# A change to a kernel

A Trainium2 kernel in Tile. Each change is traced through the code before it is run; then its result is given, and at the end why.

## The inputs

From the reference program:

~~~python
kernel_name = 'mk_adj_preln_d1_adj_768_5037e4'
def setup_inputs(seed: int = 0):
    np.random.seed(seed)
    _w = jnp.asarray
    def _rec_inputs():
        import jax
        import jax.numpy as jnp
        _gk = jax.random.key(seed)
        x = -0.001003 + 1 * jax.random.normal(jax.random.fold_in(_gk, 1), (64, 256, 768), jnp.float32)
        _a = jax.random.bernoulli(jax.random.fold_in(_gk, 2), 0.015625, (64, 256, 256))
        adj = _a.astype(jnp.int32)
        return x, adj
    x, adj = _rec_inputs()
    def _L0_gnn_setup():
        import jax, jax.numpy as jnp
        import numpy as np
        B, L, H = (8, 256, 768)
        R = 128
        NUM_REL = 80
        NUM_BASE = NUM_REL // 2
        key = jax.random.key(seed)
        ks = jax.random.split(key, 12)
        s = 0.02
        E = jax.random.normal(ks[3], (NUM_REL, R), jnp.float32) * s
        E = E.at[0].set(0.0)
        return {'hidden_states': jax.random.normal(ks[0], (B, L, H), jnp.float32), 'heads': jax.random.randint(ks[1], (B, L, L), 0, 2), 'rels': jax.random.randint(ks[2], (B, L, L), 0, NUM_BASE), 'E': E, 'Wadj': jax.random.normal(ks[4], (H, H), jnp.float32) * s, 'badj': jnp.zeros((H,), jnp.float32), 'Wrev': jax.random.normal(ks[5], (H, H), jnp.float32) * s, 'brev': jnp.zeros((H,), jnp.float32), 'Wself': jax.random.normal(ks[6], (H, H), jnp.float32) * s, 'bself': jnp.zeros((H,), jnp.float32), 'Wr': jax.random.normal(ks[7], (H, R), jnp.float32) * s, 'br': jnp.zeros((H,), jnp.float32), 'Wrr': jax.random.normal(ks[8], (H, R), jnp.float32) * s, 'brr': jnp.zeros((H,), jnp.float32)}
    _L0_gnn_all = _L0_gnn_setup()
    _L0_gnn_in = {k: v for k, v in _L0_gnn_all.items() if k in ('E', 'Wadj', 'badj', 'Wrev', 'brev', 'Wself', 'bself', 'Wr', 'br', 'Wrr', 'brr', )}
    del _L0_gnn_all
    return {
        "x": x,
        "adj": adj,
        "L0_gnn_E": _L0_gnn_in["E"],
        "L0_gnn_Wadj": _L0_gnn_in["Wadj"],
        "L0_gnn_badj": _L0_gnn_in["badj"],
        "L0_gnn_Wrev": _L0_gnn_in["Wrev"],
        "L0_gnn_brev": _L0_gnn_in["brev"],
        "L0_gnn_Wself": _L0_gnn_in["Wself"],
        "L0_gnn_bself": _L0_gnn_in["bself"],
        "L0_gnn_Wr": _L0_gnn_in["Wr"],
        "L0_gnn_br": _L0_gnn_in["br"],
        "L0_gnn_Wrr": _L0_gnn_in["Wrr"],
        "L0_gnn_brr": _L0_gnn_in["brr"],
    }
~~~

## The kernel

This version passes the check below.

~~~python
from contextlib import ExitStack
import concourse.bass as bass
import concourse.tile as tile
from concourse import mybir
from concourse.bass import ts
from concourse.masks import make_identity
from concourse._compat import with_exitstack
F32 = mybir.dt.float32
F32R = mybir.dt.float32r
BF16 = mybir.dt.bfloat16
I32 = mybir.dt.int32
AF = mybir.ActivationFunctionType
ALU = mybir.AluOpType
AX = mybir.AxisListType
P = 128
EPS = 1e-5
MEAN, RSTD, RDEG, RRDEG = 8, 9, 10, 11
PRODUCTS = {
    11: ("a1", "-12 +22 +10"),
    10: ("b2-a1", "+22 -11"),
    3: ("a1+b1", "+12 -02 -11"),
    2: ("a2+b2", "+21 -01 -22"),
    5: ("b0+b1", "-10"),
    9: ("a0+a2", "-20"),
    7: ("a1+a2", "+22"),
    8: ("a1+b0+b1", "+10 -02"),
    6: ("a0+a2+b2", "+20 -01"),
    15: ("b1+b2", "+11"),
    14: ("a0+a1+b0+b1", "+02"),
    12: ("a0+a2+b0+b2", "+01"),
    4: ("b2", "+21 -11 -20"),
    13: ("a0", "+00 -02 -20"),
    1: ("b0", "+00 -01 -10"),
}
LEFT = {
    "b2-a1": ("b2", ALU.subtract, "a1", "t1"),
    "a1+b1": ("a1", ALU.add, "b1", "t2"),
    "a2+b2": ("a2", ALU.add, "b2", "t0"),
    "b0+b1": ("b0", ALU.add, "b1", "t1"),
    "a1+a2": ("a1", ALU.add, "a2", "t2"),
    "a0+a2": ("a0", ALU.add, "a2", "a2"),
    "a1+b0+b1": ("a1", ALU.add, "b0+b1", "a1"),
    "a0+a2+b2": ("a0", ALU.add, "a2+b2", "a2+b2"),
    "b1+b2": ("b1", ALU.add, "b2", "b1"),
    "a0+a1+b0+b1": ("a0", ALU.add, "a1+b0+b1", "a1+b0+b1"),
    "a0+a2+b0+b2": ("b0", ALU.add, "a0+a2+b2", "a0+a2+b2"),
}
AHEAD = ("b2-a1", "a1+b1", "a2+b2")
ROWS = ((0, 1, None), (1, 2, None), (0, 2, None), (0, 0, 2), (1, 1, None), (1, 0, 1))
ORDER = (
    (11, "w", None, ((-1, 0, 2),), ()),
    (10, "z", None, ((1, 1, 2),), ()),
    (3, "w", 1, ((1, 1, 2),), ("b0+b1",)),
    (2, "z", 0, ((1, 0, 1),), ("a1+a2",)),
    (5, "y", None, ((-1, 1, 0),), ("a0+a2",)),
    (9, "x", None, ((-1, 0, 0),), ("a1+b0+b1", "a0+a2+b2")),
    (7, "v", None, ((1, 0, 1, 2),), ("b1+b2",)),
    (8, "y", None, ((-1, 1, 2),), ()),
    (6, "x", None, ((-1, 0, 1),), ("a0+a1+b0+b1",)),
    (15, "u", None, ((1, 1, 1, 2),), ("a0+a2+b0+b2",)),
    (14, "y", 2, ((1, 0, 2),), ()),
    (12, "x", 4, ((1, 1, 1),), ()),
    (4, "t", None, ((-1, 0, 1), (1, 1, 1)), ()),
    (13, "y", 3, ((1, 0, 0),), ()),
    (1, "x", 5, ((1, 1, 0),), ()),
)
@with_exitstack
def kernel_body(
    ctx: ExitStack,
    tc: tile.TileContext,
    x: bass.AP,
    x_t: bass.AP,
    adj: bass.AP,
    e_t: bass.AP,
    wadj_t: bass.AP,
    wrev_t: bass.AP,
    wself_t: bass.AP,
    wr_t: bass.AP,
    wrr_t: bass.AP,
    bias: bass.AP,
    out: bass.AP,
):
    nc = tc.nc
    B, L, H = x.shape
    NREL = e_t.shape[1]
    NBASE = NREL // 2
    C = L // P
    F = H // P
    HO = H // 2
    NB = H // 3
    NROW = 5
    x_v = x.rearrange("b (c p) d -> b p c d", p=P)
    xt_v = x_t.rearrange("b (f p) i -> b p f i", p=P)
    adj_v = adj.rearrange("b (c p) s j -> b p c s j", p=P)
    out_v = out.rearrange("b (c p) d -> b p c d", p=P)
    const = ctx.enter_context(tc.tile_pool(name="const", bufs=1))
    ident = const.tile([P, P], F32, name="ident")
    make_identity(nc, ident)
    ones = const.tile([P, 1], F32, name="ones")
    nc.vector.memset(ones, 1.0)
    half = const.tile([P, C], F32, name="half")
    nc.vector.memset(half, -0.5)
    others = const.tile([P, B], F32, name="others")
    flag = const.tile([1, 1], I32, name="flag")
    def main_path(main: ExitStack):
        pool1 = main.enter_context(tc.tile_pool(name="pool1", bufs=1))
        pool2 = main.enter_context(tc.tile_pool(name="pool2", bufs=2))
        pool3 = main.enter_context(tc.tile_pool(name="pool3", bufs=3))
        dram = main.enter_context(tc.tile_pool(name="dram", bufs=3, space=bass.MemoryType.DRAM))
        ps2 = main.enter_context(tc.tile_pool(name="ps2", bufs=2, space=bass.MemoryType.PSUM))
        ps1 = main.enter_context(tc.tile_pool(name="ps1", bufs=1, space=bass.MemoryType.PSUM))
        W = {n: pool1.tile([P, F, NB], F32, name=f"w{n}") for n in PRODUCTS}
        rows = pool1.tile([P, len(ROWS), NB], F32R, name="rows")
        tok = [pool1.tile([P, C, NROW], F32, name=f"tok{i}") for i in range(2)]
        cols = [pool1.tile([P, C, 64], F32, name=f"cols{i}") for i in range(2)]
        def load_weights():
            for n, (_, right) in PRODUCTS.items():
                k, o = int(right[1]), int(right[2])
                v = (wadj_t, wrev_t, wself_t)[k].rearrange("(f p) o -> p f o", p=P)
                nc.scalar.dma_start(W[n], v[:, :, ts(o, NB)])
        single = {right[1:]: n for n, (_, right) in PRODUCTS.items() if len(right) == 3}
        turned = set()
        def turn(n):
            if PRODUCTS[n][1][0] == "-" and n not in turned:
                nc.scalar.activation(W[n], W[n], AF.Copy, scale=-1.0)
                turned.add(n)
        def combine_weights(n):
            first, *others = PRODUCTS[n][1].split()
            if not others:
                turn(n)
            for k, other in enumerate(others):
                m = single[other[1:]]
                turn(m)
                if other[0] == PRODUCTS[m][1][0]:
                    if first[0] == "-" and k == 0:
                        nc.vector.tensor_sub(W[n], W[m], W[n])
                    else:
                        nc.vector.tensor_add(W[n], W[n], W[m])
                else:
                    assert first[0] == "+" or k > 0
                    nc.vector.tensor_sub(W[n], W[n], W[m])
        R = {}
        def load_rows():
            R["eT"] = pool1.tile([P, NREL], F32, name="eT")
            nc.sync.dma_start(R["eT"], e_t)
            R["wr"] = [pool1.tile([P, H], F32, tag=f"t{k}", name=f"wr{k}") for k in range(2)]
            nc.sync.dma_start(R["wr"][0], wr_t)
            nc.sync.dma_start(R["wr"][1], wrr_t)
            brow = R["brow"] = pool3.tile([P, H], F32, tag="x", name="brow")
            nc.gpsimd.memset(brow, 0.0)
            pick = R["pick"] = pool1.tile([P, 2, P], F32, tag="t2", name="pick")
            nc.gpsimd.memset(pick, 0.0)
            R["full"] = pool2.tile([P, len(ROWS), NB], F32, tag="X", name="rows_full")
            nc.gpsimd.memset(R["full"], 0.0)
            for q in range(4):
                nc.sync.dma_start(brow[q * 32 : q * 32 + NROW, :], bias)
        def prepare_rows():
            eT, wr, brow, pick, full = (R[n] for n in ("eT", "wr", "brow", "pick", "full"))
            for k, at in ((0, 1), (1, NBASE + 1)):
                to = pick[:, k, :].rearrange("p (q r) -> p q r", q=4)[:, :, 3 + k]
                nc.vector.tensor_copy(to, eT[:, at : at + 1].to_broadcast([P, 4]))
            for n in range(2):
                pr = ps2.tile([P, 512], F32, tag="pa", name=f"pr{n}")
                for k in range(2):
                    nc.tensor.matmul(pr[:, :HO], pick[:, k, :], wr[k][:, ts(n, HO)], start=(k == 0), stop=(k == 1))
                nc.vector.tensor_add(brow[:, ts(n, HO)], brow[:, ts(n, HO)], pr[:, :HO])
            hi = pool1.tile([P, len(ROWS), NB], F32R, tag="hx", name="rows_hi")
            for c in range(C):
                at = slice(c * 64, (c + 1) * 64)
                for k, (of, plus, minus) in enumerate(ROWS):
                    if of == c and minus is None:
                        nc.vector.tensor_copy(full[at, k, :], brow[at, ts(plus, NB)])
                    elif of == c:
                        nc.vector.tensor_sub(full[at, k, :], brow[at, ts(plus, NB)], brow[at, ts(minus, NB)])
            nc.scalar.activation(hi, full, AF.Copy)
            nc.vector.tensor_sub(rows, full, hi.bitcast(F32))
            for q in (0, 2):
                at = slice(q * 32, (q + 1) * 32)
                nc.scalar.activation(rows[at], hi[at].bitcast(F32), AF.Copy)
        S = [{} for _ in range(B)]
        def load(b):
            s = S[b]
            s["x"] = pool3.tile([P, C, H], F32, tag="x", name=f"x_{b}")
            nc.sync.dma_start(s["x"], x_v[b])
            s["adj"] = pool1.tile([P, C, 2, L], I32, tag="adj", name=f"adj_{b}")
            nc.sync.dma_start(s["adj"], adj_v[b])
            s["xT"] = pool1.tile([P, F, L], F32, tag="xT", name=f"xT_{b}")
            nc.sync.dma_start(s["xT"], xt_v[b])
        def degrees(b):
            s = S[b]
            s["a"] = pool2.tile([P, C, 2, L], F32R, tag="a", name=f"a_{b}")
            for c in range(C):
                for k in range(2):
                    nc.scalar.activation(
                        s["a"][:, c, k, :], s["adj"][:, c, k, :], AF.Copy, accum_out=tok[b % 2][:, c, 4 - k : 5 - k]
                    )
        def statistics(b):
            s = S[b]
            t, v = tok[b % 2], cols[b % 2]
            stats = pool2.tile([P, C, 2, 6], F32, tag="stats", name=f"stats_{b}")
            for c in range(C):
                for n in range(2):
                    nc.vector.bn_stats(stats[:, c, n, :], s["x"][:, c, ts(n, HO)])
                nc.vector.bn_aggr(v[:, c, MEAN : RSTD + 1], stats[:, c, :, :])
            nc.vector.tensor_scalar(v[:, :, RSTD], v[:, :, RSTD], EPS, None, op0=ALU.add)
            nc.gpsimd.tensor_tensor(v[:, :, RSTD], v[:, :, RSTD], half, op=ALU.pow)
            junk = pool1.tile([P, C, L], BF16, tag="junk", name=f"junk_{b}")
            a = s["adj"][:, :, 1, :]
            nc.vector.scalar_tensor_tensor(
                junk, a, 1.0, a, op0=ALU.is_equal, op1=ALU.not_equal, accum_out=others[:, b : b + 1]
            )
            nc.vector.tensor_scalar(t[:, :, 0:2], t[:, :, 3:5], 0.0, None, op0=ALU.is_gt)
            nc.vector.tensor_scalar(v[:, :, RDEG : RRDEG + 1], t[:, :, 3:5], 1.0, None, op0=ALU.max)
            nc.vector.reciprocal(v[:, :, RDEG : RRDEG + 1], v[:, :, RDEG : RRDEG + 1])
            to = v.rearrange("p c (k r) -> p c k r", k=2)[:, :, :, :NROW]
            nc.vector.tensor_copy(to, t.unsqueeze(2).to_broadcast([P, C, 2, NROW]))
        def spread(b):
            s = S[b]
            v = cols[b % 2]
            pt = ps1.tile([P, P], F32, tag="pt", name=f"pt_{b}")
            nc.tensor.transpose(pt, v.rearrange("p c k -> p (c k)"), ident)
            s["tokT"] = pool3.tile([P, P], F32R, tag="tokT", name=f"tokT_{b}")
            nc.scalar.activation(s["tokT"], pt, AF.Copy)
            line = pool2.tile([P, P], F32, tag="line", name=f"line_{b}")
            nc.scalar.activation(line, pt, AF.Copy)
            d = dram.tile([4, C, P], F32, tag="d", name=f"d_{b}")
            for c in range(C):
                nc.sync.dma_start(d[:, c, :], line[c * 64 + MEAN : c * 64 + RRDEG + 1, :])
            s["row"] = pool1.tile([P, 4, L], F32, tag="row", name=f"row_{b}")
            nc.sync.dma_start(
                s["row"].rearrange("p k i -> p (k i)"), d.rearrange("k c p -> (k c p)").partition_broadcast(P)
            )
        def normalise(b):
            s = S[b]
            v = cols[b % 2]
            s["hi"] = pool1.tile([P, C, H], F32R, tag="hl0", name=f"hi_{b}")
            s["lo"] = pool1.tile([P, C, H], F32R, tag="hl1", name=f"lo_{b}")
            hx = pool1.tile([P, C, H], F32, tag="hx", name=f"hx_{b}")
            for c in range(C):
                rstd = v[:, c, RSTD : RSTD + 1]
                nc.vector.tensor_scalar(
                    hx[:, c, :], s["x"][:, c, :], v[:, c, MEAN : MEAN + 1], 0.0, op0=ALU.subtract, op1=ALU.max
                )
                nc.scalar.activation(s["hi"][:, c, :], hx[:, c, :], AF.Copy, scale=rstd)
                nc.vector.scalar_tensor_tensor(
                    s["lo"][:, c, :], hx[:, c, :], rstd, s["hi"][:, c, :].bitcast(F32), op0=ALU.mult, op1=ALU.subtract
                )
        def new_left(b):
            S[b]["X"] = pool2.tile([P, F, 3, L], F32, tag="X", name=f"X_{b}")
        def self_features(b):
            s = S[b]
            xT, row = s["xT"], s["row"]
            for k, op in ((0, ALU.subtract), (1, ALU.mult)):
                nc.gpsimd.tensor_tensor(xT, xT, row[:, k : k + 1, :].to_broadcast([P, F, L]), op=op)
            nc.scalar.activation(s["X"][:, :, 2, :], xT, AF.Relu)
        def aggregate(b, f):
            s = S[b]
            pa = ps2.tile([P, 512], F32, tag="pa", name=f"pa_{b}_{f}")
            k = 0
            for c in range(C):
                for part in ("hi", "lo"):
                    nc.tensor.matmul(
                        pa, s[part][:, c, ts(f, P)], s["a"][:, c, :, :].rearrange("p s i -> p (s i)"),
                        start=(k == 0), stop=(k == 2 * C - 1),
                    )
                    k += 1
            nc.vector.tensor_mul(
                s["X"][:, f, 0:2, :].rearrange("p s i -> p (s i)"), pa, s["row"][:, 2:4, :].rearrange("p s i -> p (s i)")
            )
        def left_blocks(b):
            X = S[b]["X"]
            S[b]["L"] = {f"{'ab'[c]}{k}": X[:, :, k, ts(c, P)] for c in range(C) for k in range(3)}
        def combine_left(b, name):
            x, op, y, home = LEFT[name]
            L = S[b]["L"]
            if home in L:
                L[name] = L[home]
            else:
                L[name] = pool1.tile([P, F, P], F32, tag=home, name=f"{name}_{b}")
            nc.gpsimd.tensor_tensor(L[name], L[x], L[y], op=op)
        def product(b, n, ps, start, row=None):
            l = S[b]["L"][PRODUCTS[n][0]]
            for f in range(F):
                nc.tensor.matmul(
                    ps, l[:, f, :], W[n][:, f, :], start=(start and f == 0), stop=(row is None and f == F - 1),
                    skip_group_check=not start,
                )
            if row is not None:
                nc.tensor.matmul(ps, S[b]["tokT"], rows[:, row, :], start=False, stop=True, skip_group_check=not start)
        def add_out(b, ps, sign, c, n, many=1):
            o = S[b]["x"][:, c, n * NB : (n + many) * NB]
            if many > 1:
                o = o.rearrange("p (k n) -> p k n", k=many)
                ps = ps.unsqueeze(1).to_broadcast([P, many, NB])
            if sign > 0:
                nc.vector.tensor_add(o, o, ps)
            else:
                nc.vector.tensor_sub(o, o, ps)
        def flag_others():
            total = pool1.tile([P, 1], F32, name="total")
            nc.vector.tensor_reduce(total, others, AX.X, ALU.add)
            pf = ps1.tile([P, P], F32, tag="pt", name="pf")
            nc.tensor.matmul(pf[:1, :1], total, ones[:, :1], start=True, stop=True)
            nc.vector.tensor_copy(flag, pf[:1, :1])
        def start():
            load(0)
            load_rows()
            degrees(0)
            load_weights()
            statistics(0)
            spread(0)
            normalise(0)
            load(1)
            new_left(0)
            self_features(0)
            for f in range(F):
                aggregate(0, f)
            left_blocks(0)
            for name in AHEAD:
                combine_left(0, name)
            combine_weights(ORDER[0][0])
            prepare_rows()
            for k in (1, 2):
                combine_weights(ORDER[k][0])
            degrees(1)
            statistics(1)
            spread(1)
            normalise(1)
        def step(t):
            M, A, N = t, t + 1, t + 2
            has_a, has_n = A < B, N < B
            if has_n:
                load(N)
            if has_a:
                new_left(A)
            banks = {}
            for k, (n, bank, row, reads, needs) in enumerate(ORDER):
                for name in needs:
                    combine_left(M, name)
                if t == 0 and k + 3 < len(ORDER):
                    combine_weights(ORDER[k + 3][0])
                start = bank not in banks
                if start:
                    pool, tag = (ps1, bank) if bank in ("x", "y") else (ps2, "q")
                    banks[bank] = pool.tile([P, 512], F32, tag=tag, name=f"{bank}_{M}")[:, :NB]
                product(M, n, banks[bank], start, row)
                for read in reads:
                    add_out(M, banks[bank], *read)
                if has_a and k in (1, 2, 3, 4, 5, 6):
                    aggregate(A, k - 1)
                if has_a and k == 5:
                    self_features(A)
                if has_n and k == 6:
                    degrees(N)
                    statistics(N)
                if has_n and k == 9:
                    spread(N)
                if has_n and k == 11:
                    normalise(N)
                if t == B - 1 and k == 2:
                    flag_others()
                if k == 13:
                    nc.sync.dma_start(out_v[M][:, 0, :], S[M]["x"][:, 0, :])
            if has_a:
                left_blocks(A)
                for name in AHEAD:
                    combine_left(A, name)
            nc.sync.dma_start(out_v[M][:, 1, :], S[M]["x"][:, 1, :])
        for i in range(2):
            nc.vector.memset(tok[i], 1.0)
            nc.vector.memset(cols[i], 0.0)
        start()
        for t in range(B):
            step(t)
    def general_path(sub: ExitStack):
        pool1 = sub.enter_context(tc.tile_pool(name="g1", bufs=1))
        psum = sub.enter_context(tc.tile_pool(name="gp", bufs=2, space=bass.MemoryType.PSUM))
        w_sb = [pool1.tile([P, F, H], F32, name=f"g_w{i}") for i in range(3)]
        for t, src in zip(w_sb, (wadj_t, wrev_t, wself_t)):
            nc.sync.dma_start(t, src.rearrange("(f p) o -> p f o", p=P))
        brow = pool1.tile([NROW, H], F32, name="g_brow")
        nc.sync.dma_start(brow, bias)
        eT = pool1.tile([P, NREL], F32, name="g_eT")
        nc.sync.dma_start(eT, e_t)
        wide = pool1.tile([P, P], F32, name="g_ones")
        nc.vector.memset(wide, 1.0)
        ew = pool1.tile([NREL, 2, H], F32, name="g_ew")
        for s, src in enumerate((wr_t, wrr_t)):
            w = pool1.tile([P, H], F32, name=f"g_wr{s}")
            nc.sync.dma_start(w, src)
            for n in range(2):
                pe = psum.tile([P, 512], F32, tag="po", name=f"g_pe{s}{n}")
                nc.tensor.matmul(pe[:NREL, :HO], eT, w[:, ts(n, HO)], start=True, stop=True)
                nc.vector.tensor_copy(ew[:, s, ts(n, HO)], pe[:NREL, :HO])
        with tc.For_i(0, B, 1) as b:
            x_sb = pool1.tile([P, C, H], F32, name="g_x")
            nc.sync.dma_start(x_sb, x_v[b])
            adj_sb = pool1.tile([P, C, 2, L], I32, name="g_adj")
            nc.sync.dma_start(adj_sb, adj_v[b])
            val = pool1.tile([P, C, 2, L], F32, name="g_val")
            nc.vector.tensor_copy(val, adj_sb)
            stats = pool1.tile([P, C, 2, 6], F32, name="g_stats")
            mv = pool1.tile([P, C, 2], F32, name="g_mv")
            h = pool1.tile([P, C, H], F32, name="g_h")
            for c in range(C):
                for n in range(2):
                    nc.vector.bn_stats(stats[:, c, n, :], x_sb[:, c, ts(n, HO)])
                nc.vector.bn_aggr(mv[:, c, :], stats[:, c, :, :])
            nc.vector.tensor_scalar(mv[:, :, 1], mv[:, :, 1], EPS, None, op0=ALU.add)
            nc.gpsimd.tensor_tensor(mv[:, :, 1], mv[:, :, 1], half, op=ALU.pow)
            for c in range(C):
                nc.vector.tensor_scalar(
                    h[:, c, :], x_sb[:, c, :], mv[:, c, 0:1], 0.0, op0=ALU.subtract, op1=ALU.max
                )
                nc.vector.tensor_scalar(h[:, c, :], h[:, c, :], mv[:, c, 1:2], None, op0=ALU.mult)
            tok = pool1.tile([P, C, NROW], F32, name="g_tok")
            nc.vector.memset(tok, 1.0)
            for k in range(2):
                nc.vector.tensor_reduce(tok[:, :, 4 - k], val[:, :, k, :], AX.X, ALU.add)
            nc.vector.tensor_scalar(tok[:, :, 0:2], tok[:, :, 3:5], 0.0, None, op0=ALU.is_gt)
            nc.vector.scalar_tensor_tensor(
                tok[:, :, 0:2], tok[:, :, 3:5], 0.0, tok[:, :, 0:2], op0=ALU.min, op1=ALU.add
            )
            tokT = pool1.tile([NROW, L], F32, name="g_tokT")
            for c in range(C):
                pt = psum.tile([P, 512], F32, tag="pt", name=f"g_pt{c}")
                nc.tensor.transpose(pt[:NROW, :P], tok[:, c, :], ident)
                nc.vector.tensor_copy(tokT[:, ts(c, P)], pt[:NROW, :P])
            pd = psum.tile([P, 512], F32, tag="pt", name="g_pd")
            for c in range(C):
                nc.tensor.matmul(
                    pd, wide, val[:, c].rearrange("p s i -> p (s i)"), start=(c == 0), stop=(c == C - 1)
                )
            rdeg = pool1.tile([P, 2 * L], F32, name="g_rdeg")
            nc.vector.tensor_scalar(rdeg, pd, 0.0, None, op0=ALU.is_le)
            nc.vector.scalar_tensor_tensor(rdeg, pd, 0.0, rdeg, op0=ALU.max, op1=ALU.add)
            nc.vector.reciprocal(rdeg, rdeg)
            left = pool1.tile([P, F, 3, L], F32, name="g_left")
            for f in range(F):
                pa = psum.tile([P, 512], F32, tag="pt", name=f"g_pa{f}")
                for c in range(C):
                    nc.tensor.matmul(
                        pa, h[:, c, ts(f, P)], val[:, c].rearrange("p s i -> p (s i)"),
                        start=(c == 0), stop=(c == C - 1),
                    )
                nc.vector.tensor_mul(left[:, f, 0:2, :].rearrange("p s i -> p (s i)"), pa, rdeg)
                ph = psum.tile([P, 512], F32, tag="po", name=f"g_ph{f}")
                for c in range(C):
                    nc.tensor.transpose(ph[:, ts(c, P)], h[:, c, ts(f, P)], ident)
                nc.vector.tensor_copy(left[:, f, 2, :], ph[:, :L])
            junk = pool1.tile([P, L], F32, name="g_junk")
            idx = pool1.tile([P, C, 2, L], F32, name="g_idx")
            for c in range(C):
                fwd, ifwd = val[:, c, 1, :], idx[:, c, 1, :]
                rev, irev = val[:, c, 0, :], idx[:, c, 0, :]
                nc.vector.tensor_scalar(ifwd, fwd, 0.0, float(NREL), op0=ALU.is_lt, op1=ALU.mult)
                nc.vector.tensor_add(ifwd, ifwd, fwd)
                nc.vector.tensor_scalar(ifwd, ifwd, 0.0, float(NREL - 1), op0=ALU.max, op1=ALU.min)
                nc.vector.tensor_scalar(irev, rev, float(NBASE), float(NREL - 1), op0=ALU.add, op1=ALU.min)
                nc.vector.scalar_tensor_tensor(irev, rev, 0.0, irev, op0=ALU.is_gt, op1=ALU.mult)
            sums = pool1.tile([P, NREL], F32, name="g_sums")
            sumsT = pool1.tile([NREL, 2, L], F32, name="g_sumsT")
            for s in range(2):
                for c in range(C):
                    for k in range(NREL):
                        nc.vector.scalar_tensor_tensor(
                            junk, idx[:, c, 1 - s, :], float(k), val[:, c, 1 - s, :], op0=ALU.is_equal, op1=ALU.mult,
                            accum_out=sums[:, k : k + 1],
                        )
                    ps = psum.tile([P, 512], F32, tag="pt", name=f"g_ps{s}{c}")
                    nc.tensor.transpose(ps[:NREL, :P], sums, ident)
                    nc.vector.tensor_copy(sumsT[:, s, ts(c, P)], ps[:NREL, :P])
            for c in range(C):
                for n in range(2):
                    terms = [(tokT[:, ts(c, P)], brow)]
                    terms += [(sumsT[:, s, ts(c, P)], ew[:, s, :]) for s in range(2)]
                    terms += [(left[:, f, s, ts(c, P)], w_sb[s][:, f, :]) for f in range(F) for s in range(3)]
                    po = psum.tile([P, 512], F32, tag="po", name=f"g_po{c}{n}")
                    for k, (lhsT, w) in enumerate(terms):
                        nc.tensor.matmul(
                            po[:, :HO], lhsT, w[:, ts(n, HO)], start=(k == 0), stop=(k == len(terms) - 1)
                        )
                    o = x_sb[:, c, ts(n, HO)]
                    nc.vector.tensor_add(o, po[:, :HO], o)
            nc.sync.dma_start(out_v[b], x_sb)
    with ExitStack() as main:
        with tc.manual_schedule():
            main_path(main)
    any_other = nc.values_load(flag[0:1, 0:1])
    with tc.If(any_other > 0), ExitStack() as sub:
        general_path(sub)
_PRE = "L0_gnn_"
_TRANSPOSED = ("E", "Wadj", "Wrev", "Wself", "Wr", "Wrr")
_ROWS = ("badj", "brev", "bself", "br", "brr")
def kernel(**inputs):
    import numpy as _np
    import concourse.bacc as _bacc
    import concourse.tile as _tile
    from concourse import mybir as _mybir
    from concourse.bass_utils import run_bass_kernel_spmd as _run
    x, adj = _np.asarray(inputs["x"]), _np.asarray(inputs["adj"])
    given = {
        "x": x,
        "x_t": x.transpose(0, 2, 1),
        "adj": _np.stack([adj.transpose(0, 2, 1), adj], axis=2),
        **{n: _np.asarray(inputs[_PRE + n]).T for n in _TRANSPOSED},
        "bias": _np.stack([_np.asarray(inputs[_PRE + n]) for n in _ROWS]),
    }
    nc = _bacc.Bacc("TRN2", target_bir_lowering=False, num_devices=1)
    arrays, args = {}, []
    for name, a in given.items():
        a = _np.ascontiguousarray(a)
        arrays[f"in_{name}_dram"] = a
        args.append(nc.dram_tensor(f"in_{name}_dram", a.shape, _mybir.dt.from_np(a.dtype), kind="ExternalInput").ap())
    args.append(nc.dram_tensor("out_0_dram", x.shape, _mybir.dt.float32, kind="ExternalOutput").ap())
    with _tile.TileContext(nc) as tc:
        kernel_body(tc, *args)
    r = _run(nc, [arrays], core_ids=[0])
    return r.results[0]["out_0_dram"]
~~~

## The check

Each version is built for the chip and then run in the instruction-level simulator with its race detector on. The run must end, and the outputs must be finite and agree with the reference within bounds. A version can fail by a data race, a semaphore race, a deadlock, NaN or inf, wrong values, a read of memory that it has not written, or a refusal by the build. The simulator fills memory that was never written with NaN and refuses most reads of bytes that still belong to an earlier tile. Tile gives a tile its slot at its first write; tiles of one tag take their slots in the order in which the code first writes them, while other ready work may be reordered; a deadlock over slots is found when the kernel is built.

## Change 1, to the kernel above

~~~diff
--- before.py
+++ after.py
@@ -16,53 +16,53 @@
 EPS = 1e-5
 MEAN, RSTD, RDEG, RRDEG = 8, 9, 10, 11
 PRODUCTS = {
+    5: ("b0+b1", "+10"),
+    7: ("a1+a2", "+22"),
+    9: ("a0+a2", "+20"),
+    15: ("b1+b2", "+11"),
+    10: ("b2-a1", "+22 -11"),
     11: ("a1", "-12 +22 +10"),
-    10: ("b2-a1", "+22 -11"),
+    2: ("a2+b2", "+21 -01 -22"),
     3: ("a1+b1", "+12 -02 -11"),
-    2: ("a2+b2", "+21 -01 -22"),
-    5: ("b0+b1", "-10"),
-    9: ("a0+a2", "-20"),
-    7: ("a1+a2", "+22"),
-    8: ("a1+b0+b1", "+10 -02"),
-    6: ("a0+a2+b2", "+20 -01"),
-    15: ("b1+b2", "+11"),
-    14: ("a0+a1+b0+b1", "+02"),
-    12: ("a0+a2+b0+b2", "+01"),
+    8: ("a1+b0+b1", "+02 -10"),
+    6: ("a0+a2+b2", "+01 -20"),
     4: ("b2", "+21 -11 -20"),
-    13: ("a0", "+00 -02 -20"),
-    1: ("b0", "+00 -01 -10"),
+    14: ("a0+a1+b0+b1", "-02"),
+    12: ("a0+a2+b0+b2", "-01"),
+    13: ("a0", "-00 +20 +02"),
+    1: ("b0", "-00 +10 +01"),
 }
 LEFT = {
+    "a1+a2": ("a1", ALU.add, "a2", "t1"),
+    "b0+b1": ("b0", ALU.add, "b1", "t2"),
+    "a2+b2": ("a2", ALU.add, "b2", "t0"),
+    "a0+a2": ("a0", ALU.add, "a2", "a2"),
+    "a1+b1": ("a1", ALU.add, "b1", "t3"),
+    "b1+b2": ("b1", ALU.add, "b2", "b1"),
     "b2-a1": ("b2", ALU.subtract, "a1", "t1"),
-    "a1+b1": ("a1", ALU.add, "b1", "t2"),
-    "a2+b2": ("a2", ALU.add, "b2", "t0"),
-    "b0+b1": ("b0", ALU.add, "b1", "t1"),
-    "a1+a2": ("a1", ALU.add, "a2", "t2"),
-    "a0+a2": ("a0", ALU.add, "a2", "a2"),
     "a1+b0+b1": ("a1", ALU.add, "b0+b1", "a1"),
     "a0+a2+b2": ("a0", ALU.add, "a2+b2", "a2+b2"),
-    "b1+b2": ("b1", ALU.add, "b2", "b1"),
     "a0+a1+b0+b1": ("a0", ALU.add, "a1+b0+b1", "a1+b0+b1"),
     "a0+a2+b0+b2": ("b0", ALU.add, "a0+a2+b2", "a0+a2+b2"),
 }
-AHEAD = ("b2-a1", "a1+b1", "a2+b2")
-ROWS = ((0, 1, None), (1, 2, None), (0, 2, None), (0, 0, 2), (1, 1, None), (1, 0, 1))
+AHEAD = ("b0+b1", "a1+a2", "a2+b2", "a0+a2", "a1+b1", "b1+b2")
+ROWS = ((0, 1, None), (1, 2, None), (0, None, 2), (0, 2, 0), (1, None, 1), (1, 1, 0))
 ORDER = (
+    (5, "y", None, ((1, 1, 0),), ()),
+    (7, "v", None, ((1, 0, 1, 2),), ()),
+    (9, "x", None, ((1, 0, 0),), ("b2-a1",)),
+    (15, "u", None, ((1, 1, 1, 2),), ()),
+    (10, "z", None, ((1, 1, 2),), ()),
     (11, "w", None, ((-1, 0, 2),), ()),
-    (10, "z", None, ((1, 1, 2),), ()),
-    (3, "w", 1, ((1, 1, 2),), ("b0+b1",)),
-    (2, "z", 0, ((1, 0, 1),), ("a1+a2",)),
-    (5, "y", None, ((-1, 1, 0),), ("a0+a2",)),
-    (9, "x", None, ((-1, 0, 0),), ("a1+b0+b1", "a0+a2+b2")),
-    (7, "v", None, ((1, 0, 1, 2),), ("b1+b2",)),
-    (8, "y", None, ((-1, 1, 2),), ()),
-    (6, "x", None, ((-1, 0, 1),), ("a0+a1+b0+b1",)),
-    (15, "u", None, ((1, 1, 1, 2),), ("a0+a2+b0+b2",)),
-    (14, "y", 2, ((1, 0, 2),), ()),
-    (12, "x", 4, ((1, 1, 1),), ()),
-    (4, "t", None, ((-1, 0, 1), (1, 1, 1)), ()),
-    (13, "y", 3, ((1, 0, 0),), ()),
-    (1, "x", 5, ((1, 1, 0),), ()),
+    (2, "z", 0, ((1, 0, 1),), ("a1+b0+b1",)),
+    (3, "w", 1, ((1, 1, 2),), ("a0+a2+b2",)),
+    (8, "y", None, ((1, 1, 2),), ()),
+    (6, "x", None, ((1, 0, 1),), ("a0+a1+b0+b1",)),
+    (4, "t", None, ((-1, 0, 1), (1, 1, 1)), ("a0+a2+b0+b2",)),
+    (14, "y", 2, ((-1, 0, 2),), ()),
+    (12, "x", 4, ((-1, 1, 1),), ()),
+    (13, "y", 3, ((-1, 0, 0),), ()),
+    (1, "x", 5, ((-1, 1, 0),), ()),
 )
 @with_exitstack
 def kernel_body(
@@ -107,24 +107,26 @@
         pool2 = main.enter_context(tc.tile_pool(name="pool2", bufs=2))
         pool3 = main.enter_context(tc.tile_pool(name="pool3", bufs=3))
         dram = main.enter_context(tc.tile_pool(name="dram", bufs=3, space=bass.MemoryType.DRAM))
+        ps3 = main.enter_context(tc.tile_pool(name="ps3", bufs=3, space=bass.MemoryType.PSUM))
         ps2 = main.enter_context(tc.tile_pool(name="ps2", bufs=2, space=bass.MemoryType.PSUM))
         ps1 = main.enter_context(tc.tile_pool(name="ps1", bufs=1, space=bass.MemoryType.PSUM))
         W = {n: pool1.tile([P, F, NB], F32, name=f"w{n}") for n in PRODUCTS}
         rows = pool1.tile([P, len(ROWS), NB], F32R, name="rows")
         tok = [pool1.tile([P, C, NROW], F32, name=f"tok{i}") for i in range(2)]
         cols = [pool1.tile([P, C, 64], F32, name=f"cols{i}") for i in range(2)]
-        def load_weights():
-            for n, (_, right) in PRODUCTS.items():
+        def load_weights(products):
+            for n in products:
+                right = PRODUCTS[n][1]
                 k, o = int(right[1]), int(right[2])
                 v = (wadj_t, wrev_t, wself_t)[k].rearrange("(f p) o -> p f o", p=P)
-                nc.scalar.dma_start(W[n], v[:, :, ts(o, NB)])
+                nc.sync.dma_start(W[n], v[:, :, ts(o, NB)])
         single = {right[1:]: n for n, (_, right) in PRODUCTS.items() if len(right) == 3}
         turned = set()
         def turn(n):
             if PRODUCTS[n][1][0] == "-" and n not in turned:
                 nc.scalar.activation(W[n], W[n], AF.Copy, scale=-1.0)
                 turned.add(n)
-        def combine_weights(n):
+        def combine_weights(n, eng):
             first, *others = PRODUCTS[n][1].split()
             if not others:
                 turn(n)
@@ -133,47 +135,56 @@
                 turn(m)
                 if other[0] == PRODUCTS[m][1][0]:
                     if first[0] == "-" and k == 0:
-                        nc.vector.tensor_sub(W[n], W[m], W[n])
+                        eng.tensor_tensor(W[n], W[m], W[n], op=ALU.subtract)
                     else:
-                        nc.vector.tensor_add(W[n], W[n], W[m])
+                        eng.tensor_tensor(W[n], W[n], W[m], op=ALU.add)
                 else:
                     assert first[0] == "+" or k > 0
-                    nc.vector.tensor_sub(W[n], W[n], W[m])
+                    eng.tensor_tensor(W[n], W[n], W[m], op=ALU.subtract)
         R = {}
         def load_rows():
-            R["eT"] = pool1.tile([P, NREL], F32, name="eT")
+            sizes = {"full": len(ROWS) * NB, "brow": H, "pick": 2 * P, "wr0": H, "wr1": H, "eT": NREL}
+            work = pool2.tile([P, sum(sizes.values())], F32, tag="X", name="rows_work")
+            at = 0
+            for n, size in sizes.items():
+                R[n] = work[:, at : at + size]
+                at += size
+            nc.gpsimd.memset(work[:, : at - 2 * H - NREL], 0.0)
+            R["full"] = R["full"].rearrange("p (k n) -> p k n", n=NB)
+            R["pick"] = R["pick"].rearrange("p (k n) -> p k n", n=P)
+            brow = R["brow"]
             nc.sync.dma_start(R["eT"], e_t)
-            R["wr"] = [pool1.tile([P, H], F32, tag=f"t{k}", name=f"wr{k}") for k in range(2)]
-            nc.sync.dma_start(R["wr"][0], wr_t)
-            nc.sync.dma_start(R["wr"][1], wrr_t)
-            brow = R["brow"] = pool3.tile([P, H], F32, tag="x", name="brow")
-            nc.gpsimd.memset(brow, 0.0)
-            pick = R["pick"] = pool1.tile([P, 2, P], F32, tag="t2", name="pick")
-            nc.gpsimd.memset(pick, 0.0)
-            R["full"] = pool2.tile([P, len(ROWS), NB], F32, tag="X", name="rows_full")
-            nc.gpsimd.memset(R["full"], 0.0)
+            nc.sync.dma_start(R["wr0"], wr_t)
+            nc.sync.dma_start(R["wr1"], wrr_t)
             for q in range(4):
                 nc.sync.dma_start(brow[q * 32 : q * 32 + NROW, :], bias)
         def prepare_rows():
-            eT, wr, brow, pick, full = (R[n] for n in ("eT", "wr", "brow", "pick", "full"))
+            eT, brow, pick = (R[n] for n in ("eT", "brow", "pick"))
+            wr = R["wr0"], R["wr1"]
             for k, at in ((0, 1), (1, NBASE + 1)):
                 to = pick[:, k, :].rearrange("p (q r) -> p q r", q=4)[:, :, 3 + k]
-                nc.vector.tensor_copy(to, eT[:, at : at + 1].to_broadcast([P, 4]))
+                nc.scalar.activation(to, eT[:, at : at + 1].to_broadcast([P, 4]), AF.Copy)
             for n in range(2):
                 pr = ps2.tile([P, 512], F32, tag="pa", name=f"pr{n}")
                 for k in range(2):
                     nc.tensor.matmul(pr[:, :HO], pick[:, k, :], wr[k][:, ts(n, HO)], start=(k == 0), stop=(k == 1))
                 nc.vector.tensor_add(brow[:, ts(n, HO)], brow[:, ts(n, HO)], pr[:, :HO])
+        def place_rows():
+            brow, full = R["brow"], R["full"]
             hi = pool1.tile([P, len(ROWS), NB], F32R, tag="hx", name="rows_hi")
             for c in range(C):
                 at = slice(c * 64, (c + 1) * 64)
                 for k, (of, plus, minus) in enumerate(ROWS):
                     if of == c and minus is None:
-                        nc.vector.tensor_copy(full[at, k, :], brow[at, ts(plus, NB)])
+                        nc.scalar.activation(full[at, k, :], brow[at, ts(plus, NB)], AF.Copy)
+                    elif of == c and plus is None:
+                        nc.scalar.activation(full[at, k, :], brow[at, ts(minus, NB)], AF.Copy, scale=-1.0)
                     elif of == c:
-                        nc.vector.tensor_sub(full[at, k, :], brow[at, ts(plus, NB)], brow[at, ts(minus, NB)])
+                        nc.gpsimd.tensor_tensor(
+                            full[at, k, :], brow[at, ts(plus, NB)], brow[at, ts(minus, NB)], op=ALU.subtract
+                        )
             nc.scalar.activation(hi, full, AF.Copy)
-            nc.vector.tensor_sub(rows, full, hi.bitcast(F32))
+            nc.gpsimd.tensor_tensor(rows, full, hi.bitcast(F32), op=ALU.subtract)
             for q in (0, 2):
                 at = slice(q * 32, (q + 1) * 32)
                 nc.scalar.activation(rows[at], hi[at].bitcast(F32), AF.Copy)
@@ -184,6 +195,8 @@
             nc.sync.dma_start(s["x"], x_v[b])
             s["adj"] = pool1.tile([P, C, 2, L], I32, tag="adj", name=f"adj_{b}")
             nc.sync.dma_start(s["adj"], adj_v[b])
+        def load_xt(b):
+            s = S[b]
             s["xT"] = pool1.tile([P, F, L], F32, tag="xT", name=f"xT_{b}")
             nc.sync.dma_start(s["xT"], xt_v[b])
         def degrees(b):
@@ -250,8 +263,11 @@
         def self_features(b):
             s = S[b]
             xT, row = s["xT"], s["row"]
-            for k, op in ((0, ALU.subtract), (1, ALU.mult)):
-                nc.gpsimd.tensor_tensor(xT, xT, row[:, k : k + 1, :].to_broadcast([P, F, L]), op=op)
+            parts = ((nc.gpsimd, 0, F),) if b > 0 else ((nc.gpsimd, 0, F // 2), (nc.vector, F // 2, F))
+            for eng, f0, f1 in parts:
+                for k, op in ((0, ALU.subtract), (1, ALU.mult)):
+                    v = xT[:, f0:f1, :]
+                    eng.tensor_tensor(v, v, row[:, k : k + 1, :].to_broadcast([P, f1 - f0, L]), op=op)
             nc.scalar.activation(s["X"][:, :, 2, :], xT, AF.Relu)
         def aggregate(b, f):
             s = S[b]
@@ -270,14 +286,14 @@
         def left_blocks(b):
             X = S[b]["X"]
             S[b]["L"] = {f"{'ab'[c]}{k}": X[:, :, k, ts(c, P)] for c in range(C) for k in range(3)}
-        def combine_left(b, name):
+        def combine_left(b, name, eng=None):
             x, op, y, home = LEFT[name]
             L = S[b]["L"]
             if home in L:
                 L[name] = L[home]
             else:
                 L[name] = pool1.tile([P, F, P], F32, tag=home, name=f"{name}_{b}")
-            nc.gpsimd.tensor_tensor(L[name], L[x], L[y], op=op)
+            (eng or nc.gpsimd).tensor_tensor(L[name], L[x], L[y], op=op)
         def product(b, n, ps, start, row=None):
             l = S[b]["L"][PRODUCTS[n][0]]
             for f in range(F):
@@ -303,60 +319,86 @@
             nc.tensor.matmul(pf[:1, :1], total, ones[:, :1], start=True, stop=True)
             nc.vector.tensor_copy(flag, pf[:1, :1])
         def start():
+            order = [n for n, *_ in ORDER]
+            order.remove(12)
+            order.remove(14)
+            order[6:6] = (12, 14)
             load(0)
-            load_rows()
+            load_xt(0)
+            load_weights(order[:2])
             degrees(0)
-            load_weights()
             statistics(0)
             spread(0)
+            load_rows()
+            load_weights(order[2:6])
+            load(1)
+            load_weights(order[6:])
             normalise(0)
-            load(1)
             new_left(0)
             self_features(0)
             for f in range(F):
                 aggregate(0, f)
+            prepare_rows()
             left_blocks(0)
-            for name in AHEAD:
-                combine_left(0, name)
-            combine_weights(ORDER[0][0])
-            prepare_rows()
-            for k in (1, 2):
-                combine_weights(ORDER[k][0])
-            degrees(1)
-            statistics(1)
-            spread(1)
-            normalise(1)
+            for k, name in enumerate(AHEAD):
+                combine_left(0, name, nc.vector if k % 2 else nc.gpsimd)
+            load_xt(1)
+            combine_weights(10, nc.vector)
+        def first_step(k):
+            if k == 0:
+                turn(12)
+                turn(14)
+            ahead = {0: (11,), 1: (2,), 2: (3,), 3: (8,), 4: (6,), 5: (4,), 7: (13,), 9: (1,)}
+            for n in ahead.get(k, ()):
+                combine_weights(n, nc.vector)
+            if k == 2:
+                place_rows()
+            if k == 5:
+                degrees(1)
+                statistics(1)
+            if k == 6:
+                normalise(1)
+            if k == 8:
+                spread(1)
+        def others_of_step(A, N, k):
+            if A is not None:
+                if k == 1:
+                    new_left(A)
+                if 1 <= k <= F:
+                    aggregate(A, k - 1)
+                if k == 3:
+                    self_features(A)
+                    if N is not None:
+                        load_xt(N)
+            if N is not None:
+                if k == 4:
+                    degrees(N)
+                    statistics(N)
+                if k == 8:
+                    spread(N)
+                if k == 9:
+                    normalise(N)
         def step(t):
             M, A, N = t, t + 1, t + 2
             has_a, has_n = A < B, N < B
+            wait = {0: 8, 1: 3}.get(t, 0)
             if has_n:
                 load(N)
-            if has_a:
-                new_left(A)
             banks = {}
             for k, (n, bank, row, reads, needs) in enumerate(ORDER):
                 for name in needs:
                     combine_left(M, name)
-                if t == 0 and k + 3 < len(ORDER):
-                    combine_weights(ORDER[k + 3][0])
+                if t == 0:
+                    first_step(k)
                 start = bank not in banks
                 if start:
-                    pool, tag = (ps1, bank) if bank in ("x", "y") else (ps2, "q")
+                    pool, tag = (ps1, bank) if bank in ("x", "y") else (ps3, "q")
                     banks[bank] = pool.tile([P, 512], F32, tag=tag, name=f"{bank}_{M}")[:, :NB]
                 product(M, n, banks[bank], start, row)
                 for read in reads:
                     add_out(M, banks[bank], *read)
-                if has_a and k in (1, 2, 3, 4, 5, 6):
-                    aggregate(A, k - 1)
-                if has_a and k == 5:
-                    self_features(A)
-                if has_n and k == 6:
-                    degrees(N)
-                    statistics(N)
-                if has_n and k == 9:
-                    spread(N)
-                if has_n and k == 11:
-                    normalise(N)
+                for at in range(k, k + 1 if k + 1 < len(ORDER) else k + 4):
+                    others_of_step(A if has_a else None, N if has_n else None, at - wait)
                 if t == B - 1 and k == 2:
                     flag_others()
                 if k == 13:
@@ -366,6 +408,7 @@
                 for name in AHEAD:
                     combine_left(A, name)
             nc.sync.dma_start(out_v[M][:, 1, :], S[M]["x"][:, 1, :])
+        nc.scalar.activation(half[:, :1], half[:, :1], AF.Copy)
         for i in range(2):
             nc.vector.memset(tok[i], 1.0)
             nc.vector.memset(cols[i], 0.0)
~~~

### Trace

1. The hunks, in order.
- `PRODUCTS`, `LEFT`, `AHEAD`, `ROWS`, `ORDER`: new signs and order, six left sums made ahead, new tag `t3`.
- Pools: `ps3` with 3 bufs for tag `q`. `load_weights(products)` moves to the sync queue and `combine_weights` takes an engine.
- `load_rows`/`prepare_rows`/`place_rows`: the pieces sit in one `work` tile of tag `X`, and some ops move to ScalarE or GpSimd.
- `load_xt` is split off, and `self_features(0)` is shared by two engines. `combine_left` takes an engine.
- `start`, `first_step`, `others_of_step`, `step`: item 1's preparation moves into step 0, with a delay `wait`. One ScalarE copy of `half[:, :1]` is added.

2. PSUM. `pa` has 2 banks, `q` has 3, and `pt`, `x`, `y` have one each: 8 of 8. In a step, `q` serves v (k=1), u (3), z (4, last read 6), w (5, last read 7) and t (10). When w opens, v was read at k=1, so a slot is free. `general_path` opens its pool after `main` closes. This fits.

3. SBUF, bytes per partition.
- Weights 15*6144=92160, rows 6144, `tok` 2*64, `cols` 1024: 99456.
- t0..t3 12288, adj 4096, xT 6144, row 4096, hl0/hl1/hx 18432, junk 1024, `total` 32: 145568.
- X 36864, a 8192, stats 192, line 1024: 191840.
- x 18432, tokT 1536: 211808.
- ident 512, ones 32, half 32, others 256, flag 32: 212672.

The limit is 224 KiB less 16 KiB, about 208 KiB, so 320 bytes remain (small tiles rounded up to 32). `t3` adds 3072 and the standalone `eT` (320) is gone. `work` holds 1536+768+256+768+768+80=4176 floats, 16704 bytes, under X's 18432. It fits, narrowly.

4. Contents of `work`. The memset covers 4176-1536-80=2560 floats, exactly full, brow and pick. `wr0`, `wr1` and `eT` are filled whole by DMA, and bias lands in `brow` after the memset. Every read has a writer.

5. Left sums, in-place hazards. Ahead: b0+b1→t2, a1+a2→t1, a2+b2→t0, then a0+a2 over a2 (both other users of a2 are done), a1+b1→t3, then b1+b2 over b1 (both users done).
- k=2: b2-a1 takes t1 again; its predecessor was read by product 7 at k=1.
- k=6: a1+b0+b1 overwrites a1, after product 11 at k=5. It reads t2, still live.
- k=7: a0+a2+b2 overwrites t0, after product 2 at k=6.
- k=9: the a0 sum overwrites after product 8 at k=8.
- k=10: the b0 sum overwrites after product 6 at k=9.
- a0, b0 and b2 stay raw for 13, 1 and 4. All clean.

6. Weights. Singles: 5:+10, 7:+22, 9:+20, 15:+11, 14:-02, 12:-01.
- 11: W7-W11, then +W5, gives 22-12+10.
- 2 adds W12 (=-01) and subtracts W7. 3 adds W14 and subtracts W15.
- 8 is 02-10 and 6 is 01-20.
- 13: W9-W13=20-00, then `other[0]` "+" against W14's "-": subtract, allowed by `k > 0`, giving 20-00+02. 1 is alike.

Readiness: 10 in `start`; 11, 2, 3, 8, 6, 4 at k=0..5 for uses at 5..10; 13 at k=7, 1 at k=9. Turns of 12 and 14 come at k=0. All precede use.

7. Do the signs close through the accumulating banks? New y is (b0+b1)10, +(a1+b0+b1)(02-10), -(a0+a1+b0+b1)02, +a0(20+02-00): term by term the negative of the old y, and its four read signs flip (+,+,-,-). x is alike: 9, 6, 12, 1 are negated, with reads +,+,-,-. z and w keep products, signs and order. `ROWS` 2..5, used only by y and x, are negated: -bias2, 2-0, -bias1, 1-0. `(0, None, 2)` reaches the branch with `scale=-1.0`. The values agree.

8. When are rows ready? `place_rows` at k=2, first used at k=6 (`row` 0). `rows_hi` in `hx` falls between `hx_0` and `hx_1` (k=6). X order: work, X_0, X_1; X_1 is first written at k-8=1, k=9, after `place_rows`. X_2 is first written in step 1 at k=4, after step 0's last product. No slot cycle.

9. Delay loop. Step 0, wait 8: at=1..6 for aggregates of item 1 at k=9..14, self_features at k=11, degrees(2) at k=12. At k=14, `range(14, 18)` gives at 6,7,8,9, so spread(2) and normalise(2) run. Step 1, wait 3: aggregates at k=4..9, degrees(3) k=7, spread k=11, normalise k=12. Middle step: aggregates 1..6, degrees(N) 4, spread 8, normalise 9. Each `row`, `hl0`, `hl1` is rewritten after the aggregates of A. In the last step A and N are None. Nothing is skipped before `left_blocks(A)`.

10. Suspicion: `load(2)` at the top of step 0 fills single-slot `adj_2` while `adj_1` is read only at k=5. Is that a deadlock? The sync queue stalls there. degrees(1) and statistics(1) need x_1, adj_1 and weights, all issued earlier on sync, as is `load_xt(1)`. The next sync DMAs are spread(1)'s at k=8, which wait for them and not the reverse. The queue resumes after k=5. `cols[1]` and `tok[1]` are next written by item 3 in step 1. No cycle.

11. x has 3 slots, now without brow: x_0, x_1, x_2; x_3 waits for x_0's output DMAs, both issued in step 0. xT_1 is loaded after self_features(0), xT_2 after self_features(1). The a tiles: a_2 at k=12 takes a_0's slot while a_1 is still read. tokT keeps M, A and N in three slots. `others[:, 63]` is written in step 61, before `flag_others`.

12. Engine legality. The moved GpSimd ops read and write SBUF only (`full`, `brow`, `hi`, `rows`); the PSUM add in `prepare_rows` stays on VectorE. GpSimd cannot access PSUM, by the Trainium skill's PSUM page, and no new operand breaks that. VectorE's two inputs all start at partition 0. GpSimd now writes `rows`, a float32r tile; the Trainium skill does not say whether it rounds as VectorE does. Its declared dtype is unchanged and the values are small residuals. A small risk stays.

13. Start order. `order` becomes 5,7,9,15,10,11,12,14,2,3,8,6,4,13,1: all fifteen load once. self_features(0) splits f 0..2 and 3..5 into disjoint halves, both read by the later Relu. The `half` copy follows its memset and keeps -0.5.

14. Weighing. No certain fault was found. The riskiest new access is the early `adj_2` load, closed by `if k == 5: degrees(1)`, whose inputs were all issued before it. The remaining doubts are the 320 spare bytes and GpSimd writing float32r. The forecast is a pass.

Verdict before the run: it passes the check (chance of passing: 85 in 100).

### Result

The version passed the check. It also gave the right result on a Trainium2 chip.

## Why change 1 passed

A near version was refused by the build:

~~~text
ValueError: Not enough space for pool "pool3" with 19.5 kb per partition, max_allocated=0 in MemoryType.SB. There was 19.34375 kb per partition left
  Pool allocated at kernel.py:108
  line 532, in kernel: kernel_body(tc, *args)
~~~

From that version to this one (the hunks that bear on the fault; 12 others are left out):

~~~diff
--- before.py
+++ after.py
@@ -135,31 +136,33 @@
                 if other[0] == PRODUCTS[m][1][0]:
                     if first[0] == "-" and k == 0:
-                        nc.vector.tensor_sub(W[n], W[m], W[n])
+                        eng.tensor_tensor(W[n], W[m], W[n], op=ALU.subtract)
                     else:
-                        nc.vector.tensor_add(W[n], W[n], W[m])
+                        eng.tensor_tensor(W[n], W[n], W[m], op=ALU.add)
                 else:
                     assert first[0] == "+" or k > 0
-                    nc.vector.tensor_sub(W[n], W[n], W[m])
+                    eng.tensor_tensor(W[n], W[n], W[m], op=ALU.subtract)
         R = {}
         def load_rows():
-            R["eT"] = pool1.tile([P, NREL], F32, name="eT")
+            sizes = {"full": len(ROWS) * NB, "brow": H, "pick": 2 * P, "wr0": H, "wr1": H, "eT": NREL}
+            work = pool2.tile([P, sum(sizes.values())], F32, tag="X", name="rows_work")
+            at = 0
+            for n, size in sizes.items():
+                R[n] = work[:, at : at + size]
+                at += size
+            nc.gpsimd.memset(work[:, : at - 2 * H - NREL], 0.0)
+            R["full"] = R["full"].rearrange("p (k n) -> p k n", n=NB)
+            R["pick"] = R["pick"].rearrange("p (k n) -> p k n", n=P)
+            brow = R["brow"]
             nc.sync.dma_start(R["eT"], e_t)
-            R["wr"] = [pool1.tile([P, H], F32, tag=f"t{k}", name=f"wr{k}") for k in range(2)]
-            nc.sync.dma_start(R["wr"][0], wr_t)
-            nc.sync.dma_start(R["wr"][1], wrr_t)
-            pick = R["pick"] = pool1.tile([P, 2, P], F32, tag="t2", name="pick")
-            nc.gpsimd.memset(pick, 0.0)
-            n_full = len(ROWS) * NB
-            work = pool2.tile([P, n_full + H], F32, tag="X", name="rows_work")
-            nc.gpsimd.memset(work, 0.0)
-            R["full"] = work[:, :n_full].rearrange("p (k n) -> p k n", n=NB)
-            brow = R["brow"] = work[:, n_full:]
+            nc.sync.dma_start(R["wr0"], wr_t)
+            nc.sync.dma_start(R["wr1"], wrr_t)
             for q in range(4):
                 nc.sync.dma_start(brow[q * 32 : q * 32 + NROW, :], bias)
         def prepare_rows():
-            eT, wr, brow, pick, full = (R[n] for n in ("eT", "wr", "brow", "pick", "full"))
+            eT, brow, pick = (R[n] for n in ("eT", "brow", "pick"))
+            wr = R["wr0"], R["wr1"]
             for k, at in ((0, 1), (1, NBASE + 1)):
                 to = pick[:, k, :].rearrange("p (q r) -> p q r", q=4)[:, :, 3 + k]
-                nc.vector.tensor_copy(to, eT[:, at : at + 1].to_broadcast([P, 4]))
+                nc.scalar.activation(to, eT[:, at : at + 1].to_broadcast([P, 4]), AF.Copy)
             for n in range(2):
                 pr = ps2.tile([P, 512], F32, tag="pa", name=f"pr{n}")
~~~

The tightest place is SBUF space. The near version still wrote `R["eT"] = pool1.tile([P, NREL], F32, name="eT")`. That costs 80*4 = 320 bytes per partition in `pool1`, whose one slot lasts for all of `main_path`.

The message says `pool3` needs 19.5 KiB (three x slots of 6144 bytes plus three tokT slots of 512, 19968 bytes) with 19.34375 KiB (19808 bytes) left. It was 160 bytes short.

This version makes eT a slice of `work = pool2.tile([P, sum(sizes.values())], F32, tag="X", name="rows_work")`. The tile holds 4176 floats, 16704 bytes, under the 18432 bytes of an X tile, so tag `X` does not grow. The 320 bytes return and 160 are spare. The deciding rules are the message's space limit and the language's rule that a tag's slots take the size of its largest tile.

Sharing tag `X` is safe because `work` is finished before X_1 takes its slot. `place_rows` stands at k=2 of step 0, while `wait` 8 puts X_1's first write at k=9. X_0 has the other slot. The memset covers 2560 floats, exactly full, brow and pick; DMAs fill wr0, wr1 and eT.

The signs also close: the y and x products, their rows and their reads are all negated together.

The trace in hindsight. Step 3 decided it, with steps 4 and 8: it named the removed eT and the fit of `work` in an X slot. One figure is off: "so 320 bytes remain". The message gives 19808 + 320 - 19968 = 160 bytes spare; the printed lines do not show where the other 160 go. The closing mention of "the 320 spare bytes" in step 14 repeats it. Step 10 also lists weights among the inputs of degrees(1) and statistics(1). Neither reads a weight tile: they read x_1, adj_1, `tok`, `cols`, `stats` and `half`. Its finding of no cycle stands. The weight, left-sum, bank and delay counts of steps 2 and 4 to 11 recount correctly. The pass settles the space doubt. The correct chip result settles the step 12 doubt about GpSimd writing the float32r `rows` for these inputs. No step rested on left-out lines.

To carry over. When a change adds a tag such as `t3` to a nearly full SBUF, add up the bytes of every pool. Where a one-time tile moves into a rotating tag, check that it fits that tag's largest tile and is last read before its slot is taken again.
